# A change to a kernel

A Trainium2 kernel in Tile for eight cores. Each change is traced through the code before it is run; then its result is given, and at the end why.

## The inputs

From the reference program:

~~~python
kernel_name = 'mk_adj_preln_d1_adj_256_335a5b'
_drawn_inputs = setup_float32
def setup_float32(seed: int = 0):
    np.random.seed(seed)
    _w = jnp.asarray
    def _rec_inputs():
        import jax
        import jax.numpy as jnp
        _gk = jax.random.key(0)
        x = -0.000929 + 1 * jax.random.normal(jax.random.fold_in(_gk, 1), (8192, 256), jnp.float32)
        _a = jax.random.bernoulli(jax.random.fold_in(_gk, 2), 0.00390625, (8192, 8192))
        _a = jnp.logical_or(_a, jnp.eye(8192, dtype=bool))
        _af = _a.astype(jnp.float32)
        _af = _af * jax.random.uniform(jax.random.fold_in(_gk, 3), (8192, 8192), jnp.float32, 0.05, 1)
        adj = _af
        return x, adj
    x, adj = _rec_inputs()
    def _L0_gnn_setup():
        import jax, jax.numpy as jnp
        import numpy as np
        N = 4096
        IN = 256
        H = 8
        D = 32
        ALPHA = 0.2
        key = jax.random.key(0)
        ks = jax.random.split(key, 9)
        xav = lambda k, sh: jax.random.normal(k, sh, jnp.float32) * np.float32(np.sqrt(2.0 / (sh[0] + sh[-1])))
        return {'x': jax.random.normal(ks[0], (N, IN), jnp.float32), 'adj_matrix': jax.random.uniform(ks[1], (N, N), jnp.float32), 'W': xav(ks[2], (H * D, IN)), 'We': xav(ks[3], (H, 1)), 'be': jnp.zeros((H,), jnp.float32), 'a_src': xav(ks[4], (H, D)), 'a_dst': xav(ks[5], (H, D)), 'Wr': xav(ks[6], (H * D, IN)), 'br': jnp.zeros((H * D,), jnp.float32)}
    _L0_gnn_all = _L0_gnn_setup()
    _L0_gnn_in = {k: v for k, v in _L0_gnn_all.items() if k in ('W', 'We', 'be', 'a_src', 'a_dst', 'Wr', 'br', )}
    del _L0_gnn_all
    return {
        "x": x,
        "adj": adj,
        "L0_gnn_W": _L0_gnn_in["W"],
        "L0_gnn_We": _L0_gnn_in["We"],
        "L0_gnn_be": _L0_gnn_in["be"],
        "L0_gnn_a_src": _L0_gnn_in["a_src"],
        "L0_gnn_a_dst": _L0_gnn_in["a_dst"],
        "L0_gnn_Wr": _L0_gnn_in["Wr"],
        "L0_gnn_br": _L0_gnn_in["br"],
    }
def setup_float32(seed=0):
    import zlib
    import numpy as np
    out = dict(_drawn_inputs(seed))
    spreads = {'L0_gnn_be': (0.0, 0.8), 'L0_gnn_br': (0.0, 0.1)}
    factors = {'L0_gnn_We': 3.947, 'L0_gnn_a_src': 2.776}
    for name, (base, spread) in spreads.items():
        noise = np.random.default_rng([zlib.crc32(name.encode()), seed]).standard_normal(out[name].shape)
        drawn = base * np.exp(spread * noise) if base else spread * noise
        out[name] = jnp.asarray(drawn.astype(out[name].dtype))
    for name, factor in factors.items():
        out[name] = (out[name] * factor).astype(out[name].dtype)
    return out
def setup_inputs():
    return {k: jnp.asarray(v).astype(jnp.bfloat16) for k, v in setup_float32(0).items()}
~~~

## The kernel

This version passes the check below.

~~~python
import collections
import contextlib
import concourse.bass as bass
from concourse import mybir
BF = mybir.dt.bfloat16
F16 = mybir.dt.float16
F32 = mybir.dt.float32
U32 = mybir.dt.uint32
ACT = mybir.ActivationFunctionType
ALU = mybir.AluOpType
AX = mybir.AxisListType
NCORE = 8
N = 8192
R = N // NCORE
NT = R // 128
F = 256
H = 8
D = 32
FH = F + H
TW = FH
PW = F + 2 * H
NP = 32
GQ = 4
HP = NP // GQ
KR = 36
KL = 40
L = 56
KO = L - KR
CG = KR - KO
NS = NP + KR
NFL = 64 + CG + 2
BIG = 1.0e30
FMIN = 1.17549435e-38
def input_shard_spec():
    return {
        "x": (("core_a", "core_b", "hbm"), None),
        "adj": (("core_a", "core_b", "hbm"), None),
    }
def kernel(tc, ins, outs):
    nc = tc.nc
    x, adj = ins["x"], ins["adj"]
    W, We, be = ins["L0_gnn_W"], ins["L0_gnn_We"], ins["L0_gnn_be"]
    a_src, a_dst = ins["L0_gnn_a_src"], ins["L0_gnn_a_dst"]
    Wr, br = ins["L0_gnn_Wr"], ins["L0_gnn_br"]
    out = outs[0]
    groups = [list(range(NCORE))]
    table = nc.dram_tensor("node_table", [N, TW], BF)
    oall = nc.dram_tensor("out_all", [NT, NCORE, 128, F], BF)
    xrd = nc.dram_tensor("residual", [NT, 128, F], F32)
    lbounce = nc.dram_tensor("lbounce", [NT, 128 * NP], F16)
    adjv = adj[:, :].rearrange("(t p) c -> p t c", p=128)
    outer = contextlib.ExitStack()
    es = contextlib.ExitStack()
    with outer, es:
        cst = outer.enter_context(tc.sbuf_pool(name="cst", bufs=1))
        pad = es.enter_context(tc.sbuf_pool(name="pad", bufs=3))
        pc = es.enter_context(tc.sbuf_pool(name="pc", bufs=2))
        pO = es.enter_context(tc.sbuf_pool(name="pO", bufs=1))
        ET = mybir.EngineType
        with tc.manual_schedule(engines={ET.Pool}):
            ident = cst.tile([128, 128], BF, name="ident")
            nc.gpsimd.memset(ident[:], 0.0)
            nc.gpsimd.affine_select(out=ident[:], in_=ident[:], compare_op=ALU.not_equal, fill=1.0, base=0,
                                    pattern=[[-1, 128]], channel_multiplier=1)
            hmask = cst.tile([128, 2, H], BF, name="hmask")
            nc.gpsimd.memset(hmask[:], 1.0)
            nc.gpsimd.affine_select(out=hmask[:], in_=hmask[:], compare_op=ALU.is_ge, fill=0.0, base=0,
                                    pattern=[[128, 2], [-D, H]], channel_multiplier=1)
            nc.gpsimd.affine_select(out=hmask[:], in_=hmask[:], compare_op=ALU.is_ge, fill=0.0, base=D - 1,
                                    pattern=[[-128, 2], [D, H]], channel_multiplier=-1)
            pks = []
            for hf in range(2):
                pk = cst.tile([128, 4096], U32, name=f"pk{hf}")
                nc.gpsimd.iota(pk[:], pattern=[[1024, 4], [1, 8], [8, 128]], base=hf * 4096, channel_multiplier=0)
                pks.append(pk)
        w_f = cst.tile([128, H], F32, name="w_f")
        id16 = cst.tile([128, 128], F16, name="id16")
        wI = cst.tile([128, H, 128], BF, name="wI")
        w_bf = cst.tile([128, H], BF, name="w_bf")
        nc.scalar.dma_start(out=w_bf[:], in_=We[:, :].rearrange("h o -> o h").to_broadcast([128, H]))
        with tc.manual_schedule(engines={ET.Pool}):
            nc.gpsimd.tensor_copy(w_f[:], w_bf[:])
            nc.gpsimd.tensor_copy(id16[:], ident[:])
            for h in range(H):
                nc.gpsimd.tensor_scalar(wI[:, h, :], ident[:], w_f[:, h:h + 1], None, op0=ALU.mult)
        pcol_i = cst.tile([128, 2], mybir.dt.int32, name="pcol_i")
        nc.gpsimd.iota(pcol_i[:], pattern=[[1, 2]], base=0, channel_multiplier=8)
        pcol = cst.tile([128, 2], F32, name="pcol")
        nc.vector.tensor_copy(pcol[:], pcol_i[:])
        ones1 = cst.tile([1, 128], BF, name="ones1")
        nc.vector.memset(ones1[:], 1.0)
        onec = cst.tile([128, 1], BF, name="onec")
        nc.vector.memset(onec[:], 1.0)
        s_hl = cst.tile([128, NT, 2, H], BF, name="s_hl")
        T = cst.tile([128, NCORE, NT * TW], BF, name="T")
        pD = es.enter_context(tc.sbuf_pool(name="pD", bufs=4))
        early = contextlib.ExitStack()
        pE = early.enter_context(tc.sbuf_pool(name="pE", bufs=8))
        a_early = []
        def load(t, i, pool):
            a_in = pool.tile([128, 2048], BF, name="a_in")
            nc.sync.dma_start(out=a_in[:], in_=adjv[:, t, i * 2048:(i + 1) * 2048])
            return a_in
        lists, gds, jfs, a_next = {}, {}, {}, []
        fl = cst.tile([128, NFL], F32, name="fl")
        nc.gpsimd.memset(fl[:], 0.0)
        def load_piece(t, c):
            a_in = a_next.pop(0) if a_next else pad.tile([128, 1024], BF, name="a_pc")
            nc.sync.dma_start(out=a_in[:], in_=adjv[:, t, c * 1024:(c + 1) * 1024])
            return a_in
        def pack_piece(c, a_in):
            hi = pks[c // 4][:].bitcast(BF).rearrange("p (c two) -> p c two", two=2)[:, :, 1]
            c0 = (c % 4) * 1024
            nc.scalar.activation(hi[:, c0:c0 + 1024], a_in, ACT.Relu)
        def top(s, cands):
            c0 = s % 32 * 128
            nc.vector.max(cands[:, s, :], pks[s // 32][:].bitcast(F32)[:, c0:c0 + 128])
        pend = collections.deque()
        def fill(n):
            for _ in range(min(n, len(pend))):
                pend.popleft()()
        def merge(t, cands):
            sl = pc.tile([128, NP + KL], F32, name="sl", bufs=8)
            res = pc.tile([128, 168], F32, name="res", bufs=1)
            lu = pc.tile([128, NP], U32, name="lu")
            lf = pc.tile([128, NP], F16, name="lf")
            c4 = cands[:].rearrange("p (a b) k -> p a b k", b=2)
            V = nc.vector
            do = pend.append
            do(lambda: V.tensor_tensor(res[:, 0:32], c4[:, :, 0, 0], c4[:, :, 1, 0], op=ALU.min))
            do(lambda: V.tensor_copy(res[:, 32:160].rearrange("p (k s) -> p k s", k=2),
                                     cands[:].rearrange("p s k -> p k s")[:, 1:3, :]))
            do(lambda: V.max(res[:, 160:168], cands[:, :, 3:8]))
            do(lambda: V.tensor_tensor(fl[:, 0:64], fl[:, 0:64], cands[:, :, 7], op=ALU.max))
            do(lambda: V.tensor_tensor(sl[:, 0:NP], c4[:, :, 0, 0], c4[:, :, 1, 0], op=ALU.max))
            def round_max(r):
                return lambda: V.max(sl[:, NP + 8 * r:NP + 8 * r + 8], res[:])
            def round_drop(r):
                return lambda: V.match_replace(res[:], sl[:, NP + 8 * r:NP + 8 * r + 8], res[:], 0.0)
            extra = [
                lambda: V.tensor_scalar(lu[:], sl[:, 0:NP].bitcast(U32), 0x3F9, None, op0=ALU.bitwise_and),
                lambda: V.tensor_copy(lf[:], lu[:]),
                lambda: nc.scalar.dma_start(out=lbounce[t, :].rearrange("(g p s) -> p g s", g=GQ, p=128),
                                            in_=lf[:].rearrange("p (g s) -> p g s", g=GQ)),
            ]
            do(lambda: V.tensor_tensor(fl[:, NFL - 1:NFL], fl[:, NFL - 1:NFL], res[:, 167:168], op=ALU.max))
            for r in range(KL // 8):
                do(round_max(r))
                if r < KL // 8 - 1:
                    if extra:
                        do(extra.pop(0))
                    do(round_drop(r))
            pend.extend(extra)
            if t % 2:
                do(lambda: V.tensor_copy(res[:, 0:KR], sl[:, NP:NS][:, ::-1]))
            do(lambda: V.tensor_tensor(fl[:, 64:65], fl[:, 64:65], sl[:, NP + KR:NP + KR + 1], op=ALU.max))
            if t % 2:
                do(lambda: V.tensor_copy(sl[:, NP:NS], res[:, 0:KR]))
            av = sl[:].bitcast(BF).rearrange("p (k two) -> p k two", two=2)[:, 0:NS, 1]
            lists[t] = (sl, av)
        def gather_rows(idx, n, name, bufs):
            gs = []
            for k0 in range(0, n, n // 2):
                g = pD.tile([128, n // 2, TW], BF, name=name, bufs=bufs)
                for k in range(n // 2):
                    nc.gpsimd.indirect_dma_start(
                        out=g[:, k, :], out_offset=None, in_=table[:, :],
                        in_offset=bass.IndirectOffsetOnAxis(ap=idx[:, k0 + k:k0 + k + 1], axis=0))
                gs.append(g)
            return gs
        def gather_own(idx):
            return gather_rows(idx, KO, "GO", 7)
        def gather_first(sl, av):
            ji = pc.tile([128, KR], U32, name="ji", bufs=8)
            nc.vector.tensor_scalar(ji[:], sl[:, NP:NS].bitcast(U32), 0x1FFF, None, op0=ALU.bitwise_and)
            jf = pc.tile([128, CG], F32, name="jf", bufs=4)
            nc.vector.scalar_tensor_tensor(jf[:], av[:, NP + KO:NS], 0.0, ji[:, KO:KR], op0=ALU.is_gt, op1=ALU.mult)
            return gather_own(ji), jf
        def gather_rest(slB, avB, avA, jfA):
            ji = pc.tile([128, KR], U32, name="ji", bufs=8)
            nc.vector.tensor_scalar(ji[:], slB[:, NP:NS].bitcast(U32), 0x1FFF, None, op0=ALU.bitwise_and)
            jf = pc.tile([128, CG], F32, name="jf", bufs=4)
            nc.vector.scalar_tensor_tensor(jf[:], avB[:, NP:NP + CG], 0.0, ji[:, 0:CG], op0=ALU.is_gt, op1=ALU.mult)
            nc.vector.tensor_tensor(jf[:], jf[:], jfA[:], op=ALU.add)
            idx = pc.tile([128, CG], U32, name="idx", bufs=4)
            nc.vector.tensor_scalar(idx[:], jf[:], float(N - 1), None, op0=ALU.min)
            ov = pc.tile([128, CG], F32, name="ov", bufs=1)
            nc.vector.scalar_tensor_tensor(ov[:], avA[:, NP + KO:NS], 0.0, avB[:, NP:NP + CG], op0=ALU.is_gt, op1=ALU.mult)
            nc.vector.tensor_tensor(fl[:, 65:65 + CG], fl[:, 65:65 + CG], ov[:], op=ALU.max)
            return [gather_rows(idx, CG, "GS", 4), gather_own(ji[:, CG:KR])]
        def finish_prep(t, cands):
            merge(t, cands)
            def gathers():
                u = t // 2
                if t % 2 == 0:
                    g0, jfs[u] = gather_first(*lists[t])
                    gds[u] = [g0]
                else:
                    gds[u] += gather_rest(*lists[t], lists[t - 1][1], jfs[u])
            pend.append(gathers)
        def new_cands():
            return pc.tile([128, 64, 8], F32, name="cands", bufs=1)
        ms = es.enter_context(tc.manual_schedule(engines={ET.DVE, ET.Activation, ET.PE}))
        with tc.sbuf_pool(name="pa", bufs=1) as pa, tc.sbuf_pool(name="pa2", bufs=3) as pa2, \
                tc.psum_pool(name="ppa", bufs=2) as ppa:
            tb = pa.tile([128, NT, TW], BF, name="tb")
            xs = pa.tile([128, NT, F], BF, name="xs")
            xv = x[:, :].rearrange("(t p) f -> p t f", p=128)
            nc.sync.dma_start(out=xs[:, 0:4, :], in_=xv[:, 0:4, :])
            nc.sync.dma_start(out=xs[:, 4:8, :], in_=xv[:, 4:8, :])
            af = pa.tile([128, 2, 2], BF, name="af")
            nc.scalar.dma_start(out=af[:, 0, :], in_=a_dst[:, :].rearrange("(c q) d -> (q d) c", c=2))
            nc.scalar.dma_start(out=af[:, 1, :], in_=a_src[:, :].rearrange("(c q) d -> (q d) c", c=2))
            w_nat = pa.tile([128, 2, F], BF, name="w_nat")
            nc.sync.dma_start(out=w_nat[:], in_=W[:, :].rearrange("(c p) k -> p c k", p=128))
            brow = pa.tile([1, PW + F], BF, name="brow")
            nc.vector.memset(brow[:], 0.0)
            nc.scalar.dma_start(out=brow[:, FH:PW], in_=be[:].unsqueeze(0))
            nc.scalar.dma_start(out=brow[:, PW:PW + F], in_=br[:].unsqueeze(0))
            wr_nat = pa.tile([128, 2, F], BF, name="wr_nat")
            nc.scalar.dma_start(out=wr_nat[:], in_=Wr[:, :].rearrange("(c p) k -> p c k", p=128))
            a_early = [load(i // 4, i % 4, pE) for i in range(8)]
            mv = pa.tile([128, NT, 2], F32, name="mv")
            sd = pa.tile([128, NT], F32, name="sd")
            rs = pa.tile([128, NT], F32, name="rs")
            nb = pa.tile([128, NT], F32, name="nb")
            def stats(ts):
                sts = [pa2.tile([128, 6], F32, name="st", bufs=4) for _ in ts]
                for t, st in zip(ts, sts):
                    nc.vector.bn_stats(st[:], xs[:, t, :])
                for t, st in zip(ts, sts):
                    nc.vector.bn_aggr(mv[:, t, :], st[:])
            def deviation(qs):
                nc.vector.tensor_scalar(sd[:, qs], mv[:, qs, 1], 1e-5, None, op0=ALU.add)
                nc.scalar.activation(sd[:, qs], sd[:, qs], ACT.Sqrt)
            def scales(qs):
                nc.vector.reciprocal(rs[:, qs], sd[:, qs])
                nc.vector.scalar_tensor_tensor(nb[:, qs], mv[:, qs, 0], -1.0, rs[:, qs], op0=ALU.mult, op1=ALU.mult)
            wT = pa.tile([128, 2, PW + F], BF, name="wT")
            def weights(src, off):
                for kc in range(2):
                    pt = ppa.tile([128, 2, 128], BF, name="pt")
                    for oc in range(2):
                        nc.tensor.transpose(pt[:, oc, :], src[:, oc, kc * 128:(kc + 1) * 128], ident[:])
                    nc.vector.tensor_copy(wT[:, kc, off:off + F], pt[:].rearrange("p c k -> p (c k)"))
                    if off == 0:
                        pw = ppa.tile([128, 2 * H], F32, name="psc")
                        for oc in range(2):
                            nc.tensor.matmul(pw[:], w_nat[:, oc, kc * 128:(kc + 1) * 128],
                                             ablk[:, oc, :, :].rearrange("p j h -> p (j h)"),
                                             start=oc == 0, stop=oc == 1)
                        nc.vector.tensor_copy(wT[:, kc, F:F + 2 * H], pw[:])
            yT = pa.tile([128, NT, 2, 128], BF, name="yT")
            tabv = table[:, :].rearrange("(r p t) c -> r p t c", r=NCORE, p=128)
            HT = NT // 2
            incs, pts, phs = [], {}, {}
            pieces = collections.deque((t, c) for t in range(2) for c in range(8))
            early_cands = new_cands()
            segs = collections.deque(range(64))
            def early_pack():
                if pieces:
                    t, c = pieces.popleft()
                    pack_piece(c, a_early[4 * t + c // 2][:, c % 2 * 1024:c % 2 * 1024 + 1024])
            def early_top(n):
                for _ in range(min(n, len(segs))):
                    top(segs.popleft(), early_cands)
            def scaled_rows(t):
                y = pa2.tile([128, F], BF, name="y")
                nc.vector.tensor_scalar(y[:], xs[:, t, :], rs[:, t:t + 1], nb[:, t:t + 1], op0=ALU.mult, op1=ALU.add)
                pts[t] = ppa.tile([128, 2, 128], BF, name="pt")
                for kc in range(2):
                    nc.tensor.transpose(pts[t][:, kc, :], y[:, kc * 128:(kc + 1) * 128], ident[:])
            def project(t):
                nc.vector.tensor_scalar(yT[:, t, :, :], pts.pop(t)[:], 0.0, None, op0=ALU.max)
                ph = ppa.tile([128, F], F32, name="ph")
                psc = ppa.tile([128, 2 * H], F32, name="psc")
                phs[t] = ph, psc
                for kc in range(2):
                    nc.tensor.matmul(ph[:], yT[:, t, kc, :], wT[:, kc, 0:F], start=kc == 0, stop=kc == 1)
                for kc in range(2):
                    nc.tensor.matmul(psc[:], yT[:, t, kc, :], wT[:, kc, F:PW], start=kc == 0, stop=False)
                nc.tensor.matmul(psc[:], ones1[:], brow[:, F:PW], start=False, stop=True)
            def rows_out(t):
                ph, psc = phs.pop(t)
                nc.scalar.copy(tb[:, t, 0:F], ph[:])
                nc.vector.tensor_scalar(tb[:, t, F:FH].bitcast(F16), psc[:, 0:H], -6.0e4, 6.0e4, op0=ALU.max, op1=ALU.min)
                nc.vector.tensor_copy(s_hl[:, t, 0, :], psc[:, H:2 * H])
                early_top(1)
                nc.vector.tensor_tensor(s_hl[:, t, 1, :], psc[:, H:2 * H], s_hl[:, t, 0, :], op=ALU.subtract)
                if t % HT == HT - 1:
                    incs.append(cc.remote_dma_broadcast_einops(
                        tabv[:, :, t + 1 - HT:t + 1, :].rearrange("r p t c -> r p (t c)"),
                        tb[:, t + 1 - HT:t + 1, :].rearrange("p t c -> p (t c)"),
                        remote_sem=rv, repeat="R p f -> S R p f"))
            lo, hi = slice(0, 4), slice(4, 8)
            stats(range(4))
            deviation(lo)
            stats(range(4, 8))
            deviation(hi)
            ablk = pa.tile([128, 2, 2, H], BF, name="ablk")
            for j in range(2):
                nc.vector.tensor_tensor(ablk[:, :, j, :], hmask[:], af[:, j, :].unsqueeze(2).to_broadcast([128, 2, H]),
                                        op=ALU.mult)
            weights(w_nat, 0)
            scales(lo)
            scales(hi)
            scaled_rows(0)
            scaled_rows(1)
            early_pack()
            with tc.collective(replica_groups=groups, shared_outs=[table[:, :]], sems=1) as cc:
                (rv,) = cc.sems
                for t in range(NT):
                    project(t)
                    if t + 2 < NT:
                        scaled_rows(t + 2)
                    early_top(1)
                    if t > 0:
                        rows_out(t - 1)
                    early_top(1)
                    early_pack()
                rows_out(NT - 1)
                cc.wait_inc(rv, sum(incs), acquire=[table[:, :]])
            early_top(2)
            weights(wr_nat, PW)
            xq = pa.tile([128, NT, F], F32, name="xq")
            a_next += [pad.tile([128, 1024], BF, name="a_pc") for _ in range(3)]
            for t in range(NT):
                pr = ppa.tile([128, F], F32, name="ph")
                for kc in range(2):
                    nc.tensor.matmul(pr[:], yT[:, t, kc, :], wT[:, kc, PW:PW + F], start=kc == 0, stop=False)
                nc.tensor.matmul(pr[:], ident[:], xs[:, t, :], start=False, stop=False)
                nc.tensor.matmul(pr[:], ones1[:], brow[:, PW:PW + F], start=False, stop=True)
                nc.scalar.copy(xq[:, t, :], pr[:])
            nc.scalar.dma_start(out=xrd[:, :, :].rearrange("t p f -> p t f"), in_=xq[:])
            for a_in in a_next:
                nc.scalar.copy(a_in[:, 0:1], xq[:, NT - 1, 0:1])
        early_top(64)
        finish_prep(0, early_cands)
        for _ in range(4):
            early_pack()
        fill(5)
        early_cands = new_cands()
        segs += range(64)
        while pend:
            fill(1)
            early_top(1)
            if len(segs) % 8 == 0:
                early_pack()
        while segs:
            early_top(1)
            if len(segs) % 8 == 0:
                early_pack()
        finish_prep(1, early_cands)
        fill(5)
        early.close()
        SPLIT = ((0, NP), (NP, NS))
        def empty_slots(t):
            mk = pc.tile([128, NS], BF, name="mk")
            nc.vector.tensor_scalar(mk[:], lists[t][1], 0.0, -BIG, op0=ALU.is_le, op1=ALU.mult)
            return mk
        def score0(t, b, mk):
            av = lists[t][1]
            k0, k1 = SPLIT[b]
            n = k1 - k0
            zp = psZ.tile([128, n, H], F32, name=f"zp{b}")
            nc.tensor.matmul(zp[:], ident[:], mk[:, k0:k1].unsqueeze(2).to_broadcast([128, n, H]), start=True, stop=False)
            for q in range(2):
                nc.tensor.matmul(zp[:], ident[:], s_hl[:, t, q, :].unsqueeze(1).to_broadcast([128, n, H]),
                                 start=False, stop=False)
            for h in range(H):
                nc.tensor.matmul(zp[:, :, h], wI[:, h, :], av[:, k0:k1], start=False, stop=False)
            return zp
        def add_target(zp, run):
            g, n, z0 = run
            b = int(z0 >= NP)
            k = z0 - SPLIT[b][0]
            nc.tensor.matmul(zp[:, k:k + n, :], id16[:], g[:, 0:n, F:FH].bitcast(F16), start=False,
                             stop=z0 + n == SPLIT[b][1])
        def onehot_masks(t, hf):
            n = 128 * NP // 2
            bc = pB.tile([128, n], F16, name="bc")
            nc.sync.dma_start(out=bc[:], in_=lbounce[t, hf * n:(hf + 1) * n].unsqueeze(0).to_broadcast([128, n]))
            oh = pB.tile([128, 2, n], BF, name="oh")
            for b in range(2):
                nc.vector.tensor_scalar(oh[:, b, :], bc[:], pcol[:, b:b + 1], None, op0=ALU.is_equal)
            return oh
        FIRST_PK = (NT - 2) * GQ + 1
        def onehot_rows(t, oh, g):
            p = t * GQ + g
            if p < FIRST_PK:
                G = pG.tile([128, HP, TW], BF, name="G")[:]
            elif p < FIRST_PK + 6:
                v = pks[(p - FIRST_PK) // 3][:].bitcast(BF)
                k0 = (p - FIRST_PK) % 3 * HP * TW
                G = v[:, k0:k0 + HP * TW].rearrange("p (s c) -> p s c", c=TW)
            else:
                G = pG.tile([128, HP, TW], BF, name="G")[:]
            ohv = oh[:].rearrange("p b (g e s) -> p b g e s", g=GQ // 2, s=HP)
            for s2 in range(HP // 2):
                pg = psG.tile([128, 2, 512], F32, name="pg")
                for q in range(2):
                    s = 2 * s2 + q
                    for b in range(2):
                        blk = 2 * (g * HP + s) + b
                        nc.tensor.matmul(pg[:, q, 0:TW], ohv[:, b, g % (GQ // 2), :, s],
                                         T[:, blk // NT, (blk % NT) * TW:(blk % NT + 1) * TW],
                                         start=b == 0, stop=b == 1)
                nc.scalar.copy(G[:, 2 * s2:2 * s2 + 2, :], pg[:, :, 0:TW])
            return G
        def new_z():
            return pc.tile([128, NS, H], F32, name="z", bufs=1)
        def leaky(z, zp, b):
            k0, k1 = SPLIT[b]
            nc.vector.tensor_tensor(z[:, k0:k1, :], z[:, k0:k1, :], zp[:], op=ALU.max)
        def scaled(z, zp, b):
            k0, k1 = SPLIT[b]
            nc.scalar.activation(z[:, k0:k1, :], zp[:], ACT.Copy, scale=0.2)
        def exps(z, P2, k0, k1, nm, l2):
            nc.vector.tensor_reduce(nm, z[:, k0:k1, :].rearrange("p k h -> p h k"), axis=AX.X, op=ALU.max, negate=True)
            for h in range(H):
                nc.scalar.activation(P2[:, k0:k1, h, :], z[:, k0:k1, h].unsqueeze(2).to_broadcast([128, k1 - k0, 2]),
                                     ACT.Exp, bias=nm[:, h:h + 1], accum_out=l2[:, h:h + 1])
        def new_weights():
            P2 = pc.tile([128, NS, H, 2], BF, name="P2")
            nm = pc.tile([128, 2, H], F32, name="nm", bufs=3)
            l2 = pc.tile([128, 2, H], F32, name="l2", bufs=3)
            return P2, nm, l2
        def weigh(P2, acc, run, shared, first=0, end=NS, later=False):
            g, n, z0 = run
            p2 = P2[:, z0:z0 + n, :, :]
            if shared is None:
                dst = g
            else:
                dst = shared
            v = lambda ap: ap[:, 0:n, 0:F].rearrange("p k (h d two) -> p k h d two", h=H, two=2)
            nc.vector.tensor_tensor(v(dst[:]), v(g[:]), p2.unsqueeze(3).to_broadcast([128, n, H, D // 2, 2]), op=ALU.mult)
            def add():
                for k in range(n):
                    nc.tensor.matmul(acc, ident[:], dst[:, k, 0:F], start=z0 + k == first, stop=z0 + k == end - 1)
            if later:
                return add
            add()
        def joint(nm, l2):
            nM = pc.tile([128, H], F32, name="nM", bufs=1)
            cw = pc.tile([128, 2, H], F32, name="cw")
            lc = pc.tile([128, 2, H], F32, name="lc", bufs=1)
            ls = pc.tile([128, H], F32, name="ls", bufs=1)
            two = lambda v: v[:].unsqueeze(1).to_broadcast([128, 2, H])
            return [
                lambda: nc.vector.tensor_tensor(nM[:], nm[:, 0, :], nm[:, 1, :], op=ALU.min),
                lambda: nc.vector.tensor_tensor(cw[:], two(nM), nm[:], op=ALU.subtract),
                lambda: nc.scalar.activation(cw[:], cw[:], ACT.Exp),
                lambda: nc.vector.tensor_tensor(lc[:], l2[:], cw[:], op=ALU.mult),
                lambda: nc.vector.tensor_tensor(ls[:], lc[:, 0, :], lc[:, 1, :], op=ALU.add),
                lambda: nc.vector.reciprocal(ls[:], ls[:]),
                lambda: nc.vector.tensor_tensor(cw[:], cw[:], two(ls), op=ALU.mult),
            ], cw
        def by_head(dst, acc, w):
            nc.vector.scalar_tensor_tensor(dst.rearrange("p (h d) -> p h d", h=H),
                                           acc.rearrange("p (h d) -> p h d", h=H), 2.0,
                                           w.unsqueeze(2).to_broadcast([128, H, D]), op0=ALU.mult, op1=ALU.mult)
        def normalize(t, accs, xr, l2, cw=None):
            o1 = pO.tile([128, F], F32, name="o1")
            if cw is None:
                rl = pc.tile([128, H], F32, name="rl")
                nc.vector.reciprocal(rl[:], l2[:, 0, :])
                by_head(o1[:], accs[0], rl[:])
            else:
                by_head(o1[:], accs[0], cw[:, 0, :])
                nc.vector.tensor_tensor(xr[:], xr[:], o1[:], op=ALU.add)
                by_head(o1[:], accs[1], cw[:, 1, :])
            ot = pO.tile([128, F], BF, name="ot", bufs=2)
            nc.vector.tensor_tensor(ot[:], o1[:], xr[:], op=ALU.add)
            with tc.collective(replica_groups=groups, shared_outs=[oall[t, :, :, :]], sems=1) as cc:
                (rv,) = cc.sems
                inc = cc.remote_dma_broadcast_einops(oall[t, :, :, :], ot[:], remote_sem=rv, repeat="R p f -> S R p f")
                cc.wait_inc(rv, inc, acquire=[oall[t, :, :, :]])
        def store(t, queue=nc.sync):
            queue.dma_start(out=out[:, :].rearrange("(r t p) f -> t r p f", r=NCORE, p=128)[t, :, :, :],
                              in_=oall[t, :, :, :])
        pG = es.enter_context(tc.sbuf_pool(name="pG", bufs=9))
        pB = es.enter_context(tc.sbuf_pool(name="pB", bufs=2))
        psG = es.enter_context(tc.psum_pool(name="psG", bufs=2))
        psA = es.enter_context(tc.psum_pool(name="psA", bufs=2))
        psZ = es.enter_context(tc.psum_pool(name="psZ", bufs=1))
        def first_rows(t):
            ohs = [onehot_masks(t, 0), onehot_masks(t, 1)]
            return [onehot_rows(t, ohs[g * 2 // GQ], g) for g in range(GQ)]
        def load_T(r):
            nc.sync.dma_start(out=T[:, r, :], in_=table[r * R:(r + 1) * R, :].rearrange("(p t) c -> p (t c)", p=128))
        todo = [(t, i) for t in range(2, NT) for i in range(4)]
        loads = collections.deque()
        state = {"load": 0, "pack": 0, "top": 0}
        def next_load():
            k = state["load"]
            if k < 2 * len(todo):
                loads.append(load_piece(todo[k // 2][0], k % 8))
                state["load"] += 1
        def next_pack():
            k = state["pack"]
            if k < 2 * len(todo):
                pack_piece(k % 8, loads.popleft()[:])
                state["pack"] += 1
                next_load()
        def next_top():
            k = state["top"]
            if k < len(todo):
                t, i = todo[k]
                if i == 0:
                    fill(5)
                    state["cands"] = new_cands()
                for q in range(16):
                    top(16 * i + q, state["cands"])
                    fill(1)
                state["top"] += 1
                next_pack()
                next_pack()
                if i == 3:
                    finish_prep(t, state["cands"])
        for _ in range(3):
            next_load()
        for i in range(6):
            next_pack()
            load_T(i)
        load_T(6)
        load_T(7)
        for i in range(4):
            next_top()
        fill(len(pend))
        mk = empty_slots(0)
        zps = [score0(0, b, mk) for b in range(2)]
        G = {0: first_rows(0)}
        row_queue = collections.deque((t, g) for t in range(1, NT) for g in range(GQ))
        halves = {}
        def produce(n):
            ps = [row_queue.popleft() for _ in range(n)]
            for t, g in ps:
                if g % (GQ // 2) == 0:
                    halves[t, g * 2 // GQ] = onehot_masks(t, g * 2 // GQ)
            for t, g in ps:
                G.setdefault(t, []).append(onehot_rows(t, halves[t, g * 2 // GQ], g))
        for i in range(4):
            next_top()
        fill(len(pend))
        own = ((KO // 2, KO // 2, CG // 2, CG // 2), (CG // 2, CG // 2, KO // 2, KO // 2))
        def slots(t):
            far = gds[t // 2][t % 2] + gds[t // 2][t % 2 + 1]
            return [(g, HP, HP * i) for i, g in enumerate(G[t])] + [(g, n, NP + z0) for g, n, z0 in zip(far, own[t % 2], (0, own[t % 2][0], 2 * own[t % 2][0], KR - own[t % 2][3]))]
        runs = slots(0)
        for run in runs:
            add_target(zps[int(run[2] >= NP)], run)
        z = new_z()
        for b in range(2):
            scaled(z, zps[b], b)
            leaky(z, zps[b], b)
        wts = new_weights()
        exps(z, wts[0], 0, NS, wts[1][:, 0, :], wts[2][:, 0, :])
        mk = empty_slots(1)
        zps = [score0(1, b, mk) for b in range(2)]
        prev = None
        quota = [4, 4, 4, 3, 1, 0, 0, 0]
        def open_tile(t):
            xr = pO.tile([128, F], F32, name="xr", bufs=2)
            nc.sync.dma_start(out=xr[:], in_=xrd[t, :, :])
            if t > 1:
                store(t - 2)
            return xr, psA.tile([128, 2, F], F32, name="acc")
        for t in range(NT - 3):
            xr, acc = open_tile(t)
            apart = [runs[i - GQ][0] if t % 2 == 0 and i >= GQ + 2 else None for i in range(len(runs))]
            P2 = wts[0]
            w = lambda i: weigh(P2, acc[:, 0, :], runs[i], apart[i])
            tops = quota[t]
            most = 2
            if t == NT - 4:
                most = 3
                while tops > 0:
                    next_top()
                    tops -= 1
            produce(3)
            if tops > 0:
                next_top()
            fill(most)
            w(0)
            produce(1)
            nruns = slots(t + 1)
            fill(most)
            w(1)
            fill(most)
            if prev is not None:
                normalize(*prev)
            if tops > 1:
                next_top()
            fill(most)
            w(2)
            for run in nruns[:GQ]:
                add_target(zps[0], run)
            fill(most)
            w(3)
            fill(most)
            nz = new_z()
            scaled(nz, zps[0], 0)
            for run in nruns[GQ:]:
                add_target(zps[1], run)
            scaled(nz, zps[1], 1)
            if tops > 2:
                next_top()
            fill(most)
            if tops > 3:
                next_top()
            fill(most)
            w(4)
            fill(most)
            if t < 2:
                produce(1)
            w(5)
            leaky(nz, zps[0], 0)
            fill(most - 1)
            leaky(nz, zps[1], 1)
            fill(most - 1)
            prev = (t, [acc[:, 0, :]], xr, wts[2])
            wts = new_weights()
            exps(nz, wts[0], 0, NS, wts[1][:, 0, :], wts[2][:, 0, :])
            fill(most)
            w(6)
            fill(most)
            w(7)
            runs = nruns
            fill(len(pend))
            if t == 4:
                marks = mark(tc, fl, groups, cst)
            mk = empty_slots(t + 2)
            zps = [score0(t + 2, b, mk) for b in range(2)]
        def far_scores(nz, zp, w, parts):
            for run in parts:
                add_target(zp, run)
            scaled(nz, zp, 1)
            leaky(nz, zp, 1)
            exps(nz, w[0], NP, NS, w[1][:, 1, :], w[2][:, 1, :])
        tA, tB, tC = NT - 3, NT - 2, NT - 1
        xr, acc = open_tile(tA)
        P2 = wts[0]
        w = lambda i, later=False: weigh(P2, acc[:, 0, :], runs[i], None, later=later)
        produce(1)
        w(0)
        produce(1)
        w(1)
        produce(1)
        normalize(*prev)
        w(2)
        nruns = slots(tB)
        for run in nruns[:GQ]:
            add_target(zps[0], run)
        nz = new_z()
        scaled(nz, zps[0], 0)
        produce(1)
        w(3)
        w(4)
        w(5)
        adds = [w(6, True), w(7, True)]
        for run in nruns[GQ:]:
            add_target(zps[1], run)
        scaled(nz, zps[1], 1)
        adds.pop(0)()
        adds.pop(0)()
        for b in range(2):
            leaky(nz, zps[b], b)
        prev = (tA, [acc[:, 0, :]], xr, wts[2])
        wts = new_weights()
        exps(nz, wts[0], 0, NS, wts[1][:, 0, :], wts[2][:, 0, :])
        mk = empty_slots(tC)
        zps = [score0(tC, b, mk) for b in range(2)]
        xr, acc = open_tile(tB)
        runs, P2 = nruns, wts[0]
        w = lambda i, later=False: weigh(P2, acc[:, 0, :], runs[i], runs[i - GQ][0] if i >= GQ + 2 else None, later=later)
        produce(1)
        w(0)
        produce(1)
        nruns = slots(tC)
        w(1)
        for run in nruns[:GQ]:
            add_target(zps[0], run)
        normalize(*prev)
        w(2)
        nz = new_z()
        scaled(nz, zps[0], 0)
        w(3)
        w(4)
        wtsB, wts = wts, new_weights()
        leaky(nz, zps[0], 0)
        exps(nz, wts[0], 0, NP, wts[1][:, 0, :], wts[2][:, 0, :])
        w(5)
        w(6)
        w(7)
        prev = (tB, [acc[:, 0, :]], xr, wtsB[2])
        for run in nruns[GQ:]:
            add_target(zps[1], run)
        scaled(nz, zps[1], 1)
        leaky(nz, zps[1], 1)
        exps(nz, wts[0], NP, NS, wts[1][:, 1, :], wts[2][:, 1, :])
        runs = nruns
        xr, acc = open_tile(tC)
        P2, nm, l2 = wts
        last = psG.tile([128, 2, 512], F32, name="pg")
        accs = [acc[:, 0, :], last[:, 0, 0:F]]
        for i in range(GQ):
            weigh(P2, accs[0], runs[i], None, 0, NP)
            if i == 1:
                normalize(*prev)
        steps, cw = joint(nm, l2)
        for i in range(GQ, 8):
            weigh(P2, accs[1], runs[i], None, NP, NS)
            for _ in range(3):
                if steps:
                    steps.pop(0)()
            if i == 6:
                store(NT - 2, nc.scalar)
            if i == 5:
                pf = mark_matmul(tc, marks, onec, psG)
        normalize(tC, accs, xr, l2, cw)
        total = mark_sum(tc, pf, cst)
        store(NT - 1, nc.scalar)
        es.close()
        over = nc.values_load(total[0:1, 0:1], min_val=0, max_val=1 << 20)
        with tc.If(over > 0):
            with tc.sbuf_pool(name="again", bufs=1) as again, tc.psum_pool(name="agp", bufs=1) as agp:
                full = recount(tc, adj, fl, again)
                total2 = mark_sum(tc, mark_matmul(tc, mark(tc, full, groups, again), onec, agp), again)
                over2 = nc.values_load(total2[0:1, 0:1], min_val=0, max_val=1 << 20)
            with tc.If(over2 > 0):
                dense(tc, adj, out, T, ident, id16, wI, s_hl, xrd, groups)
def mark(tc, fl, groups, pool):
    nc = tc.nc
    fm = pool.tile([128, 1], F32, name="fm")
    nc.vector.tensor_reduce(fm[:], fl[:], axis=AX.X, op=ALU.max)
    fb = pool.tile([128, 2], BF, name="fb")
    nc.vector.tensor_scalar(fb[:], fm[:].to_broadcast([128, 2]), FMIN, None, op0=ALU.is_ge)
    fa = pool.tile([128, NCORE, 2], BF, name="fa")
    with tc.collective(replica_groups=groups, shared_outs=[fa[:]], sems=1) as cc:
        (rv,) = cc.sems
        inc = cc.remote_dma_broadcast_einops(fa[:], fb[:], remote_sem=rv, repeat="R p f -> S p R f")
        cc.wait_inc(rv, inc, acquire=[fa[:]])
    return fa
def mark_matmul(tc, fa, onec, psum):
    pf = psum.tile([128, 2, 512], F32, name="pg")
    tc.nc.tensor.matmul(pf[0:1, 0, 0:NCORE], onec[:], fa[:, :, 0], start=True, stop=True)
    return pf
def mark_sum(tc, pf, pool):
    nc = tc.nc
    fs = pool.tile([1, 1], F32, name="fs")
    nc.vector.tensor_reduce(fs[:], pf[0:1, 0, 0:NCORE], axis=AX.X, op=ALU.add)
    fi = pool.tile([1, 1], mybir.dt.int32, name="fi")
    nc.vector.tensor_copy(fi[:], fs[:])
    return fi
def recount(tc, adj, fl, pool):
    nc = tc.nc
    fx = pool.tile([128, NFL], F32, name="fx")
    nc.vector.tensor_copy(fx[:, 64:NFL], fl[:, 64:NFL])
    nc.vector.memset(fx[:, 0:64], 0.0)
    with tc.For_i(0, NT, 1) as i:
        a = pool.tile([128, 64, 128], BF, name="a")
        nc.sync.dma_start(out=a[:].rearrange("p s c -> p (s c)"), in_=adj[bass.ds(i * 128, 128), :])
        nc.vector.tensor_scalar(a[:], a[:], 0.0, None, op0=ALU.is_gt)
        n = pool.tile([128, 64], F32, name="n")
        nc.vector.tensor_reduce(n[:], a[:], axis=AX.X, op=ALU.add)
        nc.vector.scalar_tensor_tensor(fx[:, 0:64], n[:], 8.5, fx[:, 0:64], op0=ALU.is_gt, op1=ALU.max)
    return fx
def dense(tc, adj, out, T, ident, id16, wI, s_hl, xrd, groups):
    nc = tc.nc
    sd = nc.dram_tensor("source_scores", [NT, 128, 2 * H], BF)
    rows = nc.dram_tensor("rows", [NT, 128, F], BF)
    rall = nc.dram_tensor("rows_all", [NCORE, 128, NT * F], BF)
    nc.sync.dma_start(out=sd[:, :, :].rearrange("t p c -> p t c"), in_=s_hl[:].rearrange("p t q h -> p t (q h)"))
    with tc.sbuf_pool(name="big", bufs=1) as big, tc.sbuf_pool(name="sm", bufs=2) as sm:
        with tc.psum_pool(name="dz", bufs=2) as dz, tc.psum_pool(name="dt", bufs=2) as dt, \
                tc.psum_pool(name="da", bufs=2) as da:
            with tc.For_i(0, NT, 1) as i:
                a = big.tile([128, N], BF, name="a")
                nc.sync.dma_start(out=a[:], in_=adj[bass.ds(i * 128, 128), :])
                st = sm.tile([128, 2, H], BF, name="st")
                nc.sync.dma_start(out=st[:], in_=sd[bass.ds(i, 1), :, :].rearrange("o p (q h) -> (o p) q h", q=2))
                xr = sm.tile([128, F], F32, name="xr")
                nc.sync.dma_start(out=xr[:], in_=xrd[bass.ds(i, 1), :, :].rearrange("o p f -> (o p) f"))
                mk = big.tile([128, N], BF, name="mk")
                nc.vector.tensor_scalar(mk[:], a[:], 0.0, -BIG, op0=ALU.is_le, op1=ALU.mult)
                ot = sm.tile([128, F], BF, name="ot")
                for h in range(H):
                    z = big.tile([128, N], F32, name="z")
                    for c in range(N // 512):
                        cs = slice(c * 512, c * 512 + 512)
                        zp = dz.tile([128, 512], F32, name="zp")
                        nc.tensor.matmul(zp[:], ident[:], mk[:, cs], start=True, stop=False)
                        nc.tensor.matmul(zp[:], wI[:, h, :], a[:, cs], start=False, stop=False)
                        for q in range(2):
                            nc.tensor.matmul(zp[:], ident[:], st[:, q, h:h + 1].to_broadcast([128, 512]),
                                             start=False, stop=False)
                        for b in range(4):
                            blk = 4 * c + b
                            k = (blk % NT) * TW + F + h
                            nc.tensor.matmul(zp[:, b * 128:b * 128 + 128],
                                             T[:, blk // NT, k:k + 1].bitcast(F16).to_broadcast([128, 128]), id16[:],
                                             start=False, stop=b == 3)
                        nc.scalar.activation(z[:, cs], zp[:], ACT.Copy, scale=0.2)
                        nc.vector.tensor_tensor(z[:, cs], z[:, cs], zp[:], op=ALU.max)
                    nm = sm.tile([128, 1], F32, name="nm")
                    nc.vector.tensor_reduce(nm[:], z[:], axis=AX.X, op=ALU.max, negate=True)
                    l = sm.tile([128, 1], F32, name="l")
                    P = big.tile([128, N], BF, name="P")
                    nc.scalar.activation(P[:], z[:], ACT.Exp, bias=nm[:], accum_out=l[:])
                    acc = da.tile([128, D], F32, name="acc")
                    for c in range(N // 512):
                        pt = dt.tile([128, 4, 128], BF, name="pt")
                        for b in range(4):
                            nc.tensor.transpose(pt[:, b, :], P[:, (4 * c + b) * 128:(4 * c + b + 1) * 128], ident[:])
                        PT = sm.tile([128, 4, 128], BF, name="PT")
                        nc.scalar.copy(PT[:], pt[:])
                        for b in range(4):
                            blk = 4 * c + b
                            k = (blk % NT) * TW + h * D
                            nc.tensor.matmul(acc[:], PT[:, b, :], T[:, blk // NT, k:k + D],
                                             start=blk == 0, stop=blk == N // 128 - 1)
                    rl = sm.tile([128, 1], F32, name="rl")
                    nc.vector.reciprocal(rl[:], l[:])
                    nc.vector.scalar_tensor_tensor(ot[:, h * D:h * D + D], acc[:], rl[:], xr[:, h * D:h * D + D],
                                                   op0=ALU.mult, op1=ALU.add)
                nc.sync.dma_start(out=rows[bass.ds(i, 1), :, :].rearrange("o p f -> (o p) f"), in_=ot[:])
        every = big.tile([128, NT, F], BF, name="every")
        nc.sync.dma_start(out=every[:], in_=rows[:, :, :].rearrange("t p f -> p t f"))
        with tc.collective(replica_groups=groups, shared_outs=[rall[:, :, :]], sems=1) as cc:
            (rv,) = cc.sems
            inc = cc.remote_dma_broadcast_einops(rall[:, :, :], every[:].rearrange("p t f -> p (t f)"), remote_sem=rv,
                                                 repeat="R p f -> S R p f")
            cc.wait_inc(rv, inc, acquire=[rall[:, :, :]])
        for r in range(NCORE):
            nc.sync.dma_start(out=out[r * R:(r + 1) * R, :].rearrange("(t p) f -> p t f", p=128),
                              in_=rall[r, :, :].rearrange("p (t f) -> p t f", t=NT))
~~~

## The check

Each version is built for the chip and then run in the instruction-level simulator with its race detector on. The run must end, and the outputs must be finite and agree with the reference within bounds. A version can fail by a data race, a semaphore race, a deadlock, NaN or inf, wrong values, a read of memory that it has not written, or a refusal by the build. The simulator fills memory that was never written with NaN and refuses most reads of bytes that still belong to an earlier tile. Tile gives a tile its slot at its first write; tiles of one tag take their slots in the order in which the code first writes them, while other ready work may be reordered; a deadlock over slots is found when the kernel is built.

## Change 1, to the kernel above

~~~diff
--- before.py
+++ after.py
@@ -572,12 +572,13 @@
             w = lambda i: weigh(P2, acc[:, 0, :], runs[i], apart[i])
             tops = quota[t]
             most = 2
+            lead = t == NT - 5
+            produce(2 if lead else 3)
             if t == NT - 4:
                 most = 3
                 while tops > 0:
                     next_top()
                     tops -= 1
-            produce(3)
             if tops > 0:
                 next_top()
             fill(most)
@@ -586,6 +587,8 @@
             nruns = slots(t + 1)
             fill(most)
             w(1)
+            if lead:
+                produce(1)
             fill(most)
             if prev is not None:
                 normalize(*prev)
@@ -611,7 +614,7 @@
             fill(most)
             w(4)
             fill(most)
-            if t < 2:
+            if t < NT - 4:
                 produce(1)
             w(5)
             leaky(nz, zps[0], 0)
@@ -641,39 +644,35 @@
         xr, acc = open_tile(tA)
         P2 = wts[0]
         w = lambda i, later=False: weigh(P2, acc[:, 0, :], runs[i], None, later=later)
-        produce(1)
-        w(0)
-        produce(1)
-        w(1)
-        produce(1)
-        normalize(*prev)
-        w(2)
         nruns = slots(tB)
         for run in nruns[:GQ]:
             add_target(zps[0], run)
+        w(0)
+        w(1)
+        produce(2)
+        normalize(*prev)
         nz = new_z()
         scaled(nz, zps[0], 0)
-        produce(1)
+        w(2)
         w(3)
-        w(4)
-        w(5)
-        adds = [w(6, True), w(7, True)]
         for run in nruns[GQ:]:
             add_target(zps[1], run)
         scaled(nz, zps[1], 1)
-        adds.pop(0)()
-        adds.pop(0)()
+        w(4)
+        w(5)
         for b in range(2):
             leaky(nz, zps[b], b)
-        prev = (tA, [acc[:, 0, :]], xr, wts[2])
-        wts = new_weights()
+        wtsA, wts = wts, new_weights()
         exps(nz, wts[0], 0, NS, wts[1][:, 0, :], wts[2][:, 0, :])
+        produce(1)
+        w(6)
+        w(7)
+        prev = (tA, [acc[:, 0, :]], xr, wtsA[2])
         mk = empty_slots(tC)
         zps = [score0(tC, b, mk) for b in range(2)]
         xr, acc = open_tile(tB)
         runs, P2 = nruns, wts[0]
         w = lambda i, later=False: weigh(P2, acc[:, 0, :], runs[i], runs[i - GQ][0] if i >= GQ + 2 else None, later=later)
-        produce(1)
         w(0)
         produce(1)
         nruns = slots(tC)
@@ -690,12 +689,12 @@
         leaky(nz, zps[0], 0)
         exps(nz, wts[0], 0, NP, wts[1][:, 0, :], wts[2][:, 0, :])
         w(5)
+        for run in nruns[GQ:]:
+            add_target(zps[1], run)
+        scaled(nz, zps[1], 1)
         w(6)
         w(7)
         prev = (tB, [acc[:, 0, :]], xr, wtsB[2])
-        for run in nruns[GQ:]:
-            add_target(zps[1], run)
-        scaled(nz, zps[1], 1)
         leaky(nz, zps[1], 1)
         exps(nz, wts[0], NP, NS, wts[1][:, 1, :], wts[2][:, 1, :])
         runs = nruns
~~~

### Trace

1. The hunks in order.
 - Loop head: `lead = t == NT - 5` (t = 3). `produce(2 if lead else 3)` moves ahead of the `t == NT - 4` tops loop. Touches `pG`, `pB`, `psG` and the `pks` views.
 - After `w(1)`: one extra `produce(1)` when `lead`.
 - `t < 2` becomes `t < NT - 4` (t = 0..3) for the late `produce(1)`.
 - Tile tA: `slots(tB)` and its first targets come first; `produce(2)` follows `w(1)`; the later targets precede `w(4)`; `w(6)`, `w(7)` fall after tile 6's `new_weights` and `exps`; `adds` goes; one `produce(1)`. Touches `zp0`, `zp1`, `z`, `P2`, `nm`, `l2`.
 - Tile tB: the first `produce(1)` goes.
 - Tile tB: far targets and `scaled` precede `w(6)`, `w(7)`.

2. Does the row queue still run out exactly? It has 7·4 = 28 entries. Old: 5+5+4+4+4 = 22 in the loop, then 4 and 2, giving 28. New: t=0: 3+1+1 = 5; t=1: 5; t=2: 5; t=3: 2+1+1+1 = 5; t=4: 3+1 = 4, total 24. Then 2+1 in tA and 1 in tB: 28. No `popleft` on an empty deque.

3. Is `G[t+1]` whole when `slots(t+1)` lists it? Rows produced by then against rows needed: t=0: 4/4; t=1: 9/8; t=2: 14/12; t=3: 15+2+1 = 18/16; t=4: 20+4 = 24/20. `slots(tB)` now opens tA with 24/24, and `slots(tC)` has 28/28. All four near runs are present each time.

4. Can the nine `G` slots jam, since ACT, DVE and PE follow code order? Number rows p = 4t+g; p 0..24 and 31 use `pG`. On even t, `w(6)` and `w(7)` write into near runs 2 and 3, so those stay live to the end.
 - t=0: 0..6 live, `w(0)` ends 0, row 7; at row 8 the live set is 2..8, seven. Leaves 4..8.
 - t=1: rows 9..11 make 4..11, eight; row 12 makes 5..12; row 13 leaves 8..13.
 - t=2: rows 14..16 make 8..16, nine; after `w(0)` row 17 makes 9..17, nine; `w(1)` ends 9, 10 and 11 are held, and the new late row 18 makes 10..18, nine. Leaves 12..18.
 - t=3: rows 19, 20 make 12..20, nine; after `w(0)` row 21 makes 13..21; after `w(1)` row 22 makes 14..22, nine; after `w(3)` row 23 makes 16..23. That explains the split for `lead`: three at the head would have made ten.
 - t=4: row 24 makes 16..24, nine; 25..27 go to `pks`.
 - Row 31 in tB comes after tile 5's four rows ended.
 Every first write finds a slot whose last accessor stands earlier in the code, so no cycle arises.

5. Do the mask slots hold (`pB`, bufs=2)? `produce` makes all masks of its batch first. t=3's `produce(2)` has p = 19, 20: mask (4,1) still needed plus new (5,0), two. t=4's batch 24, 25, 26 makes (6,0) and (6,1), while (5,1) ended with row 23: two. tA's 28, 29 need one. Never three.

6. Are the masks' `lbounce` rows written beforehand? Tops k = 8..23 run as 4,4,4,3,1 over t = 0..4, so tile 4 finishes prep in t=0, tile 5 in t=1, tile 6 in t=2, tile 7 in t=4, each drained by `fill(len(pend))` at the trip's end. Row 20 (tile 5) is first used in t=3, row 24 (tile 6) in t=4, row 28 (tile 7) in tA. Each store is emitted before its load.

7. The sharpest question: at t=4, `produce(3)` now precedes the last `next_top()`, and rows 25 and 26 overwrite `pks`. Does that top still need the bytes? `FIRST_PK` = 25, so 25, 26, 27 land in `pks[0]`, each 8·264 = 2112 bf16, 6336 of 8192. The remaining top is k = 23, i.e. tile 7, i = 3, segments 48..63, and `pks[s // 32]` is `pks[1]`. The `pks[0]` segments of tile 7 were k = 20, 21, run in t=3. Could a pack still write `pks[0]`? Six packs lead, two follow each top: 6 + 2·21 = 48 at k = 20, so packing is over. Rows 28..30, which use `pks[1]`, come in the tail after k = 23. The index `s // 32` closes it. The merge reads `cands` rather than `pks`.

8. Tail tA, weights. `wtsA, wts = wts, new_weights()` allocates tile 6's `P2` while tile 5's is still read by `w(6)` and `w(7)`: two live, bufs 2, and tile 4's ended in t=4. `nm` and `l2` have three slots. The lambda reads `P2`, `runs` and `acc` late, but `runs, P2 = nruns, wts[0]` and `open_tile(tB)` stand after `w(7)`. `prev` carries `wtsA[2]`, tile 5's sums. The right bytes are used.

9. Tail tA, scores. `zps` holds `score0(6)`. Near targets, `scaled`, far targets, `scaled`, then both `leaky`, then `exps` over 0..NS: each read follows its write. `z` has one slot; tile 5's `exps` was emitted in t=4. `score0(tC)` reuses `zp0`/`zp1` after both `leaky`. The accumulations stay in separate banks: `psG` 4, `psA` 2, `psZ` 2, so the interleaved PE groups clear no one else's bits; the Trainium skill's PSUM page ties a clear to one bank.

10. Far targets moved earlier: do gathers wait on something now behind them? GS of unit 3 needs GS of unit 1, ended by t=3. GO holds seven: at GO(7) tiles 4, 5, 6 hold six, and the second half needs GO(4), ended by t=4's `w(4)`. In tA and tB those releases are already past. Targets read columns F:FH, `weigh` writes 0:F, so the in-place products disturb nothing.

11. Tile tB. `w(6)` and `w(7)` write into rows 26 and 27 (`pks[0]` views), which `w(2)` and `w(3)` had consumed; n = 8 matches HP. Far targets of tile 7 read GS(3), whose product goes apart, so GS is intact for tile 7. `scaled(nz, zps[1], 1)` writes slots NP..NS, disjoint from the earlier `exps` over 0..NP, and `leaky` and `exps` follow.

12. `xr` and `acc` have two each: tile 6's need tile 4's, ended by `normalize(*prev)` in tA, ahead of `open_tile(tB)`. Closed.

13. Weighing: no fault was found. The riskiest new access is row 25's write into `pks[0]` before top 23, closed by `pks[s // 32]` with s of at least 48; next is the nine-deep `pG` occupancy, which peaks at exactly nine. The forecast is that the version passes.

Verdict before the run: it passes the check (chance of passing: 93 in 100).

### Result

The version passed the check.

## Why change 1 passed

A near version deadlocked:

~~~text
concourse.bass_interp.DeadlockException: Deadlock detected!
Tile GO_2853 (needed by I-2856, InstDMACopy from kernel.py::166) is waiting for a slot of tag 'GO' (without tag= or offset=, a tile's tag is its name) of pool 'pD' (bufs=7); all of that tag's slots are held by GO_1381, GO_1412, GO_1854, GO_1885, GO_2365, GO_2396, GO_2822.
Tile G_2969 (needed by I-2975, InstTensorCopy from kernel.py::408) is waiting for a slot of tag 'G' (without tag= or offset=, a tile's tag is its name) of pool 'pG' (bufs=9); all of that tag's slots are held by G_2062, G_2218, G_2467, G_2492, G_2517, G_2574, G_2735, G_2919, G_2944.
[cut]
~~~

From that version to this one:

~~~diff
--- before.py
+++ after.py
@@ -573,5 +573,6 @@
             tops = quota[t]
             most = 2
-            produce(3)
+            lead = t == NT - 5
+            produce(2 if lead else 3)
             if t == NT - 4:
                 most = 3
@@ -587,4 +588,6 @@
             fill(most)
             w(1)
+            if lead:
+                produce(1)
             fill(most)
             if prev is not None:
~~~

The tightest place is tag `G` in `pG`, `bufs=9`. The extra late row (`if t < NT - 4`) makes t=2 end at row 18, so trip 3 opens with rows 12 to 18 live: seven. `produce(2 if lead else 3)` adds rows 19 and 20, exactly nine. Row 21 follows `w(0)`, which ends row 12, and row 22 follows `w(1)`, which ends row 13.

The near version kept `produce(3)` there, so row 21 would have been a tenth. Its message fits: a `G_2969` copy waits while nine `G` tiles hold every slot. Reading them as rows 12 to 20 is inferred from the count.

The slot could not come free. PE runs in code order, so row 21's matmuls precede `w(0)`'s additions. A row needs four `pg` tiles and `psG` has two, freed by the very ACT copies that wait for `G`. The `GO_2853` wait follows: tiles 3, 4 and 5 hold six of seven slots, the first half of tile 6 the seventh, and the next release is tile 3's `w(6)`, behind the same blockage.

The kernel before the change kept `produce(3)` safely because `if t < 2` ended t=2 at row 17, giving rows 12 to 20. The rule for these rows, whose PE and ACT work runs in code order: a slot's last reader must stand earlier in code order than the new tile's first write. It does not bind the `GO` gathers: in the passing version too, the second half of tile 6 is emitted in t=2 and takes the slot that `w(6)` of t=3 frees.

On a chip. No chip run of this version is shown, and a pass in the simulator leaves that open.

The trace in hindsight. The forecast was right. Step 4 decided it: it counted rows 12 to 20 as nine at the head of t=3 and said of the split that "three at the head would have made ten", which is the near version's deadlock. Step 10's count of seven `GO` slots agrees with the `GO` wait in that message. The pass settles, for the simulator, the doubt about row 25 overwriting `pks[0]` in step 7 and about the moved weights and scores in steps 8, 9 and 11. No step rested on left-out lines.

To carry over. When a change makes rows earlier in an in-order software pipeline, recount the live tiles of the pool trip by trip, the carry-over from the previous trip included, and check that each new tile's slot is released by an access already emitted.
